# Moving part of the last looked-up pair's stack copy from the Scalar engine to the Vector engine, with its own semaphore

A Trainium2 kernel in raw Bass, reviewed for correctness before it was run.

## The reference

~~~python
import numpy as np
import jax
import jax.numpy as jnp
def _softmax(x, axis=-1):
    return jax.nn.softmax(x, axis=axis)
def _gelu(x):
    return jax.nn.gelu(x, approximate=True)
def _silu(x):
    return jax.nn.silu(x)
def _sigmoid(x):
    return jax.nn.sigmoid(x)
def _layernorm(x, axis=-1, eps=1e-05):
    m = jnp.mean(x, axis=axis, keepdims=True)
    v = jnp.var(x, axis=axis, keepdims=True)
    return (x - m) / jnp.sqrt(v + eps)
def _scatter_add(tgt, idx, src, axis=0):
    return tgt.at[idx].add(src)
def _segment_sum(src, seg, n):
    return jax.ops.segment_sum(src, seg, n)
kernel_name = 'mk_dlrm_tower_d1_rec_r8_43e828'
def setup_inputs(seed: int=0):
    np.random.seed(seed)
    _w = jnp.asarray
    def _rec_inputs():
        import jax
        import jax.numpy as jnp
        _tk = jax.random.key(seed)
        dense_ctx = jax.random.normal(jax.random.fold_in(_tk, 190), (512, 16), jnp.float32)
        ids = jnp.stack([jax.random.randint(jax.random.fold_in(_tk, 200 + f), (512,), 0, v, jnp.int32) for f, v in enumerate([125000, 1000, 1250, 12500, 1250, 12500, 125000, 1250, 1250, 12500, 125000, 125000, 12500, 1000, 12500, 125000, 12500, 12500, 12500, 1250, 12500, 12500, 1250, 125000, 1000, 12500, 12500, 1000, 1000, 12500, 12500, 1000, 1000, 1000, 12500, 1250, 12500, 12500, 1250])], axis=1)
        tbl_0 = 0.05 * jax.random.normal(jax.random.fold_in(_tk, 500 + 0), (125000, 32), jnp.float32)
        tbl_1 = 0.05 * jax.random.normal(jax.random.fold_in(_tk, 500 + 1), (1000, 32), jnp.float32)
        tbl_2 = 0.05 * jax.random.normal(jax.random.fold_in(_tk, 500 + 2), (1250, 32), jnp.float32)
        tbl_3 = 0.05 * jax.random.normal(jax.random.fold_in(_tk, 500 + 3), (12500, 32), jnp.float32)
        tbl_4 = 0.05 * jax.random.normal(jax.random.fold_in(_tk, 500 + 4), (1250, 32), jnp.float32)
        tbl_5 = 0.05 * jax.random.normal(jax.random.fold_in(_tk, 500 + 5), (12500, 32), jnp.float32)
        tbl_6 = 0.05 * jax.random.normal(jax.random.fold_in(_tk, 500 + 6), (125000, 32), jnp.float32)
        tbl_7 = 0.05 * jax.random.normal(jax.random.fold_in(_tk, 500 + 7), (1250, 32), jnp.float32)
        tbl_8 = 0.05 * jax.random.normal(jax.random.fold_in(_tk, 500 + 8), (1250, 32), jnp.float32)
        tbl_9 = 0.05 * jax.random.normal(jax.random.fold_in(_tk, 500 + 9), (12500, 32), jnp.float32)
        tbl_10 = 0.05 * jax.random.normal(jax.random.fold_in(_tk, 500 + 10), (125000, 32), jnp.float32)
        tbl_11 = 0.05 * jax.random.normal(jax.random.fold_in(_tk, 500 + 11), (125000, 32), jnp.float32)
        tbl_12 = 0.05 * jax.random.normal(jax.random.fold_in(_tk, 500 + 12), (12500, 32), jnp.float32)
        tbl_13 = 0.05 * jax.random.normal(jax.random.fold_in(_tk, 500 + 13), (1000, 32), jnp.float32)
        tbl_14 = 0.05 * jax.random.normal(jax.random.fold_in(_tk, 500 + 14), (12500, 32), jnp.float32)
        tbl_15 = 0.05 * jax.random.normal(jax.random.fold_in(_tk, 500 + 15), (125000, 32), jnp.float32)
        tbl_16 = 0.05 * jax.random.normal(jax.random.fold_in(_tk, 500 + 16), (12500, 32), jnp.float32)
        tbl_17 = 0.05 * jax.random.normal(jax.random.fold_in(_tk, 500 + 17), (12500, 32), jnp.float32)
        tbl_18 = 0.05 * jax.random.normal(jax.random.fold_in(_tk, 500 + 18), (12500, 32), jnp.float32)
        tbl_19 = 0.05 * jax.random.normal(jax.random.fold_in(_tk, 500 + 19), (1250, 32), jnp.float32)
        tbl_20 = 0.05 * jax.random.normal(jax.random.fold_in(_tk, 500 + 20), (12500, 32), jnp.float32)
        tbl_21 = 0.05 * jax.random.normal(jax.random.fold_in(_tk, 500 + 21), (12500, 32), jnp.float32)
        tbl_22 = 0.05 * jax.random.normal(jax.random.fold_in(_tk, 500 + 22), (1250, 32), jnp.float32)
        tbl_23 = 0.05 * jax.random.normal(jax.random.fold_in(_tk, 500 + 23), (125000, 32), jnp.float32)
        tbl_24 = 0.05 * jax.random.normal(jax.random.fold_in(_tk, 500 + 24), (1000, 32), jnp.float32)
        tbl_25 = 0.05 * jax.random.normal(jax.random.fold_in(_tk, 500 + 25), (12500, 32), jnp.float32)
        tbl_26 = 0.05 * jax.random.normal(jax.random.fold_in(_tk, 500 + 26), (12500, 32), jnp.float32)
        tbl_27 = 0.05 * jax.random.normal(jax.random.fold_in(_tk, 500 + 27), (1000, 32), jnp.float32)
        tbl_28 = 0.05 * jax.random.normal(jax.random.fold_in(_tk, 500 + 28), (1000, 32), jnp.float32)
        tbl_29 = 0.05 * jax.random.normal(jax.random.fold_in(_tk, 500 + 29), (12500, 32), jnp.float32)
        tbl_30 = 0.05 * jax.random.normal(jax.random.fold_in(_tk, 500 + 30), (12500, 32), jnp.float32)
        tbl_31 = 0.05 * jax.random.normal(jax.random.fold_in(_tk, 500 + 31), (1000, 32), jnp.float32)
        tbl_32 = 0.05 * jax.random.normal(jax.random.fold_in(_tk, 500 + 32), (1000, 32), jnp.float32)
        tbl_33 = 0.05 * jax.random.normal(jax.random.fold_in(_tk, 500 + 33), (1000, 32), jnp.float32)
        tbl_34 = 0.05 * jax.random.normal(jax.random.fold_in(_tk, 500 + 34), (12500, 32), jnp.float32)
        tbl_35 = 0.05 * jax.random.normal(jax.random.fold_in(_tk, 500 + 35), (1250, 32), jnp.float32)
        tbl_36 = 0.05 * jax.random.normal(jax.random.fold_in(_tk, 500 + 36), (12500, 32), jnp.float32)
        tbl_37 = 0.05 * jax.random.normal(jax.random.fold_in(_tk, 500 + 37), (12500, 32), jnp.float32)
        tbl_38 = 0.05 * jax.random.normal(jax.random.fold_in(_tk, 500 + 38), (1250, 32), jnp.float32)
        _rk = jax.random.fold_in(_tk, 7)
        W_top1 = 0.0363456 * jax.random.normal(jax.random.fold_in(_tk, 801), (757, 512), jnp.float32)
        W_top2 = 0.0441942 * jax.random.normal(jax.random.fold_in(_tk, 802), (512, 256), jnp.float32)
        W_top3 = 0.0625 * jax.random.normal(jax.random.fold_in(_tk, 803), (256, 1), jnp.float32)
        b_top1 = jnp.zeros((512,), jnp.float32)
        b_top2 = jnp.zeros((256,), jnp.float32)
        return (dense_ctx, ids, tbl_0, tbl_1, tbl_2, tbl_3, tbl_4, tbl_5, tbl_6, tbl_7, tbl_8, tbl_9, tbl_10, tbl_11, tbl_12, tbl_13, tbl_14, tbl_15, tbl_16, tbl_17, tbl_18, tbl_19, tbl_20, tbl_21, tbl_22, tbl_23, tbl_24, tbl_25, tbl_26, tbl_27, tbl_28, tbl_29, tbl_30, tbl_31, tbl_32, tbl_33, tbl_34, tbl_35, tbl_36, tbl_37, tbl_38, W_top1, b_top1, W_top2, b_top2, W_top3)
    dense_ctx, ids, tbl_0, tbl_1, tbl_2, tbl_3, tbl_4, tbl_5, tbl_6, tbl_7, tbl_8, tbl_9, tbl_10, tbl_11, tbl_12, tbl_13, tbl_14, tbl_15, tbl_16, tbl_17, tbl_18, tbl_19, tbl_20, tbl_21, tbl_22, tbl_23, tbl_24, tbl_25, tbl_26, tbl_27, tbl_28, tbl_29, tbl_30, tbl_31, tbl_32, tbl_33, tbl_34, tbl_35, tbl_36, tbl_37, tbl_38, W_top1, b_top1, W_top2, b_top2, W_top3 = _rec_inputs()
    def _L0_rec_setup():
        import jax, jax.numpy as jnp
        import numpy as np
        F = 39
        def _pair_indices(f):
            row, col = ([], [])
            for i in range(f - 1):
                for j in range(i + 1, f):
                    row.append(i)
                    col.append(j)
            return (np.array(row, np.int32), np.array(col, np.int32))
        ROW, COL = _pair_indices(F)
        key = jax.random.key(seed)
        k1, k2 = jax.random.split(key)
        B, k = (1024, 32)
        P = F * (F - 1) // 2
        inputs = jax.random.normal(k1, (B, F, k), dtype=jnp.float32)
        w = jax.random.normal(k2, (k, P, k), dtype=jnp.float32)
        return {'inputs': inputs, 'w': w}
    _L0_rec_all = _L0_rec_setup()
    _L0_rec_in = {k: v for k, v in _L0_rec_all.items() if k in ('w',)}
    del _L0_rec_all
    return {'dense_ctx': dense_ctx, 'ids': ids, 'tbl_0': tbl_0, 'tbl_1': tbl_1, 'tbl_2': tbl_2, 'tbl_3': tbl_3, 'tbl_4': tbl_4, 'tbl_5': tbl_5, 'tbl_6': tbl_6, 'tbl_7': tbl_7, 'tbl_8': tbl_8, 'tbl_9': tbl_9, 'tbl_10': tbl_10, 'tbl_11': tbl_11, 'tbl_12': tbl_12, 'tbl_13': tbl_13, 'tbl_14': tbl_14, 'tbl_15': tbl_15, 'tbl_16': tbl_16, 'tbl_17': tbl_17, 'tbl_18': tbl_18, 'tbl_19': tbl_19, 'tbl_20': tbl_20, 'tbl_21': tbl_21, 'tbl_22': tbl_22, 'tbl_23': tbl_23, 'tbl_24': tbl_24, 'tbl_25': tbl_25, 'tbl_26': tbl_26, 'tbl_27': tbl_27, 'tbl_28': tbl_28, 'tbl_29': tbl_29, 'tbl_30': tbl_30, 'tbl_31': tbl_31, 'tbl_32': tbl_32, 'tbl_33': tbl_33, 'tbl_34': tbl_34, 'tbl_35': tbl_35, 'tbl_36': tbl_36, 'tbl_37': tbl_37, 'tbl_38': tbl_38, 'W_top1': W_top1, 'b_top1': b_top1, 'W_top2': W_top2, 'b_top2': b_top2, 'W_top3': W_top3, 'L0_rec_w': _L0_rec_in['w']}
def reference(dense_ctx, ids, tbl_0, tbl_1, tbl_2, tbl_3, tbl_4, tbl_5, tbl_6, tbl_7, tbl_8, tbl_9, tbl_10, tbl_11, tbl_12, tbl_13, tbl_14, tbl_15, tbl_16, tbl_17, tbl_18, tbl_19, tbl_20, tbl_21, tbl_22, tbl_23, tbl_24, tbl_25, tbl_26, tbl_27, tbl_28, tbl_29, tbl_30, tbl_31, tbl_32, tbl_33, tbl_34, tbl_35, tbl_36, tbl_37, tbl_38, W_top1, b_top1, W_top2, b_top2, W_top3, L0_rec_w):
    import jax
    import jax.numpy as jnp
    def _L0_rec_ref(inputs, w):
        import jax, jax.numpy as jnp
        import numpy as np
        F = 39
        def _pair_indices(f):
            row, col = ([], [])
            for i in range(f - 1):
                for j in range(i + 1, f):
                    row.append(i)
                    col.append(j)
            return (np.array(row, np.int32), np.array(col, np.int32))
        ROW, COL = _pair_indices(F)
        p = inputs[:, ROW, :]
        q = inputs[:, COL, :]
        return jnp.einsum('bpc,apc,bpa->bp', p, w, q)
    e = jnp.stack([tbl_0[ids[:, 0]], tbl_1[ids[:, 1]], tbl_2[ids[:, 2]], tbl_3[ids[:, 3]], tbl_4[ids[:, 4]], tbl_5[ids[:, 5]], tbl_6[ids[:, 6]], tbl_7[ids[:, 7]], tbl_8[ids[:, 8]], tbl_9[ids[:, 9]], tbl_10[ids[:, 10]], tbl_11[ids[:, 11]], tbl_12[ids[:, 12]], tbl_13[ids[:, 13]], tbl_14[ids[:, 14]], tbl_15[ids[:, 15]], tbl_16[ids[:, 16]], tbl_17[ids[:, 17]], tbl_18[ids[:, 18]], tbl_19[ids[:, 19]], tbl_20[ids[:, 20]], tbl_21[ids[:, 21]], tbl_22[ids[:, 22]], tbl_23[ids[:, 23]], tbl_24[ids[:, 24]], tbl_25[ids[:, 25]], tbl_26[ids[:, 26]], tbl_27[ids[:, 27]], tbl_28[ids[:, 28]], tbl_29[ids[:, 29]], tbl_30[ids[:, 30]], tbl_31[ids[:, 31]], tbl_32[ids[:, 32]], tbl_33[ids[:, 33]], tbl_34[ids[:, 34]], tbl_35[ids[:, 35]], tbl_36[ids[:, 36]], tbl_37[ids[:, 37]], tbl_38[ids[:, 38]]], axis=1)
    z = _L0_rec_ref(e, L0_rec_w)
    z = z.reshape(z.shape[0], -1)
    h = jnp.concatenate([z, dense_ctx], axis=1)
    h = jnp.maximum(h @ W_top1 + b_top1, 0.0)
    h = jnp.maximum(h @ W_top2 + b_top2, 0.0)
    y = h @ W_top3
    return y
_drawn_inputs = setup_inputs
def setup_inputs(seed=0):
    import zlib
    import numpy as np
    out = dict(_drawn_inputs(seed))
    spreads = {'b_top1': (0.0, 0.1), 'b_top2': (0.0, 0.1)}
    factors = {}
    for name, (base, spread) in spreads.items():
        noise = np.random.default_rng([zlib.crc32(name.encode()), seed]).standard_normal(out[name].shape)
        drawn = base * np.exp(spread * noise) if base else spread * noise
        out[name] = jnp.asarray(drawn.astype(out[name].dtype))
    for name, factor in factors.items():
        out[name] = (out[name] * factor).astype(out[name].dtype)
    return out
~~~

## The kernel before

This version passed the check below.

~~~python
import numpy as np
from contextlib import ExitStack
import concourse.bass as bass
import concourse.mybir as mybir
BATCH = 512
ITEMS = 39
DIM = 32
DENSE = 16
HIDDEN1 = 512
HIDDEN2 = 256
LANES = 128
QUAD = 4
BATCH_TILES = BATCH // LANES
BLOCKS = -(-ITEMS // QUAD)
LAST_BLOCK = BLOCKS - 1
LAST = ITEMS - 1
CHUNK_TILES = 16
STAGED = CHUNK_TILES // QUAD
WINDOW = 2 * DIM + QUAD
M1 = HIDDEN1 // LANES
M2 = HIDDEN2 // LANES
def pair_index(i, j):
    return i * (2 * ITEMS - i - 1) // 2 + j - i - 1
def mixed_of(n):
    return n // 2 if n < LAST_BLOCK else LAST_BLOCK // 2
def plan_tiles():
    lower_inside = [(3, {1: 1, 2: 2}), (0, {3: 3}), (1, {0: 0})]
    lower_mixed = (2, {0: 0, 1: 1})
    upper_inside = [(1, {0: 0, 3: 3}), (2, {1: 1}), (3, {2: 2})]
    upper_mixed = (0, {2: 2, 3: 3})
    def moved(n, one):
        return QUAD * n + one[0], {q: QUAD * n + i for q, i in one[1].items()}
    tiles = []
    for j in range(ITEMS):
        n = j // QUAD
        tiles += [(("block", b), [(j, {q: QUAD * b + q for q in range(QUAD)})]) for b in range(n)]
        if j % QUAD == QUAD - 1:
            upper = n % 2 or n == LAST_BLOCK - 1
            inside = upper_inside if upper else lower_inside
            tiles.append((("block", n), [moved(n, one) for one in inside]))
            if n % 2:
                tiles.append((("mixed", mixed_of(n)), [moved(n - 1, lower_mixed), moved(n, upper_mixed)]))
        elif j == LAST - 1:
            tiles.append((("mixed", mixed_of(n)), [moved(n, (1, {0: 0})), moved(n - 1, upper_mixed)]))
        elif j == LAST:
            tiles.append((("block", n), [moved(n, lower_mixed)]))
    return [t for k in range(0, len(tiles), 2) for t in sorted(tiles[k:k + 2], key=lambda t: factor_slot(t[0]))]
def factor_slot(factor):
    kind, k = factor
    return k if kind == "block" else BLOCKS + k % MIXED_SLOTS
MIXED_SLOTS = 2
MIXED = mixed_of(LAST_BLOCK) + 1
TILES = plan_tiles()
N_TILES = len(TILES)
PASSES = [(s, j, pairs) for s, (factor, passes) in enumerate(TILES) for j, pairs in passes]
UNITS = N_TILES // 2
ROUNDS = -(-N_TILES // QUAD)
W_CHUNKS = -(-len(PASSES) // CHUNK_TILES)
W_SLOTS = 2
CHUNK_ROUNDS = DIM // QUAD
Z_CHUNKS = -(-ROUNDS // CHUNK_ROUNDS)
Z_LAST_ROUND = [min(CHUNK_ROUNDS * (c + 1), ROUNDS) - 1 for c in range(Z_CHUNKS)]
DENSE_HALF = DENSE // 2
DENSE_ROW = DIM - DENSE_HALF
assert N_TILES % QUAD == 2 and QUAD * (ROUNDS - 1) <= DIM * (Z_CHUNKS - 1) + DENSE_ROW
PRODUCT_SLOTS = 4
SPLIT_SLOTS = 3
LOOKED_UP = 2 * QUAD
SHORT_ROWS = 1000
TABLE_CHUNKS = 8
CHUNK_ROWS = SHORT_ROWS // TABLE_CHUNKS
HALVES = 2
HALF_CHUNKS = TABLE_CHUNKS // HALVES
ONE_HOT_SLOTS = 4
LAST_LOOKED_UP = (LOOKED_UP - 2, LOOKED_UP - 1)
GATHERED_BLOCK = LOOKED_UP // QUAD
assert CHUNK_ROWS <= LANES and CHUNK_ROWS * TABLE_CHUNKS == SHORT_ROWS
assert {tuple(sorted((i, j))) for s, j, pairs in PASSES for i in pairs.values()} == {
    (i, j) for j in range(ITEMS) for i in range(j)}
def units_before(c):
    return PASSES[min(CHUNK_TILES * (c + 1), len(PASSES)) - 1][0] // 2 + 1
def z_place(s):
    r = s // QUAD
    return r // CHUNK_ROUNDS, s % QUAD, QUAD * (r % CHUNK_ROUNDS)
def first_round(wanted):
    return min(s for s, t in enumerate(TILES) if wanted(t)) // QUAD
LAST_MADE = ("block", GATHERED_BLOCK - 1)
def plan_turns():
    pairs = [(j, j + 1) for j in range(0, LAST - 2, 2)] + [(LAST - 2,), (LAST - 1,), (LAST,)]
    uses = []
    for pair in pairs:
        uses.append((first_round(lambda t: any(j in pair for j, _ in t[1])), ("items", pair)))
    for n in range(GATHERED_BLOCK, BLOCKS):
        uses.append((first_round(lambda t: t[0] == ("block", n) or t[0] == ("mixed", mixed_of(n)) and n * QUAD in
                                 [i - i % QUAD for _, p in t[1] for i in p.values()]), ("block", n)))
    ahead, turns, free = [], [None] * ROUNDS, ROUNDS - 1
    for use, turn in sorted(uses, reverse=True):
        r = min(use - (1 if use < 8 else 2), free)
        if r > 0:
            turns[r], free = turn, r - 1
        else:
            ahead.insert(0, turn)
    place = ahead.index(("items", LAST_LOOKED_UP))
    ahead[place:place] = [("block", n) for n in range(GATHERED_BLOCK - 1)]
    ahead.append(LAST_MADE)
    return ahead, turns
TURNS_AHEAD, TURNS = plan_turns()
assert TURNS[1][0] == "items"
TURN_ORDER = TURNS_AHEAD + [t for t in TURNS if t]
TURN_INDEX = {t: k for k, t in enumerate(TURN_ORDER)}
ITEM_TURN = {j: TURN_INDEX[t] for t in TURN_ORDER if t[0] == "items" for j in t[1]}
ITEM_PAIRS = [t[1] for t in TURN_ORDER if t[0] == "items"]
LAST_TURN_ROUND = max(r for r in range(ROUNDS) if TURNS[r])
IN_TURNING_BANK = [t for t in TURN_ORDER
                   if t != LAST_MADE and (t[0] == "block" or t[1][0] >= LOOKED_UP)]
GATHERED_PAIRS = [pair for pair in ITEM_PAIRS if pair[0] >= LOOKED_UP]
MIXED_UNIT = {t[0][1]: s // 2 for s, t in enumerate(TILES) if t[0][0] == "mixed"}
EARLY_CHUNKS = 2
def first_chunk(m):
    return EARLY_CHUNKS if m >= 2 else 0
def plan_fillers():
    def halves(m, c):
        return [(m, c, None)] if c in (0, first_chunk(m)) else [(m, c, half) for half in range(2)]
    fillers, queue = [None] * ROUNDS, []
    resume = 0
    waiting = [part for c in range(EARLY_CHUNKS, Z_CHUNKS - 1) for part in halves(2, c)]
    for r in range(ROUNDS):
        if r - 2 in Z_LAST_ROUND[:-1]:
            c = Z_LAST_ROUND.index(r - 2)
            queue += [part for m in ((2, 3) if c < EARLY_CHUNKS else (0, 1)) for part in halves(m, c)]
            if c == EARLY_CHUNKS - 1:
                queue += [part for done in range(EARLY_CHUNKS) for m in (0, 1) for part in halves(m, done)]
        if r > LAST_TURN_ROUND and not queue and r - 2 >= Z_LAST_ROUND[waiting[0][1]]:
            queue.append(waiting.pop(0))
        if queue and r >= resume and (not TURNS[r] or TURNS[r][0] == "items"):
            fillers[r] = queue.pop(0)
            if fillers[r] == (3, EARLY_CHUNKS - 1, 1):
                resume = r + 3
    return fillers, queue + waiting
FILLERS, UNFILLED = plan_fillers()
EARLY_ROUND = FILLERS.index((3, EARLY_CHUNKS - 1, 1))
W_CUT_HALVES = [4, 7, 12, 15]
W_HEADS_AHEAD = {0: (0, 1), 2: (2, 3)}
W_CUT_AHEAD = len(W_CUT_HALVES)
W_CUT_ROUND = {2 * (c - W_CUT_AHEAD) + 1: c for c in range(W_CUT_AHEAD, W_CHUNKS)}
def one_hot_index(pair, half, j):
    return HALVES * pair[0] + 2 * half + j - pair[0]
FIRST_PAIRS = sum(kind == "items" for kind, _ in TURNS_AHEAD)
def build(nc, order, dense_t, ids, short_ids, short_tables, table_rows, tables, w_tiles, w1, b1, w2, b2, w3,
          identity, summing, placing, selecting, out):
    f32 = mybir.dt.float32
    f32r = mybir.dt.float32r
    ALU = mybir.AluOpType
    ACT = mybir.ActivationFunctionType
    with ExitStack() as stack:
        def sbuf(name, shape, dtype=f32):
            return stack.enter_context(nc.sbuf_tensor(name, shape, dtype))
        def psum(name, shape):
            return stack.enter_context(nc.psum_tensor(name, shape, f32))
        def sem(name):
            return stack.enter_context(nc.semaphore(name))
        ids_sb = sbuf("ids_sb", [LANES, BATCH_TILES, ITEMS], mybir.dt.int32)
        identity_sb = sbuf("identity_sb", [LANES, LANES])
        identity_r = sbuf("identity_r", [LANES, LANES], f32r)
        summing_sb = sbuf("summing_sb", [LANES, WINDOW])
        placing_sb = sbuf("placing_sb", [DENSE, 2, DIM])
        dense_sb = sbuf("dense_sb", [DENSE, BATCH])
        selecting_sb = sbuf("selecting_sb", [2 * DIM, (2 * QUAD - 1) * DIM])
        selecting_r = sbuf("selecting_r", [2 * DIM, (2 * QUAD - 1) * DIM], f32r)
        table_rows_sb = sbuf("table_rows_sb", [CHUNK_ROWS, TABLE_CHUNKS])
        rows_sb = sbuf("rows_sb", [LANES, BLOCKS - GATHERED_BLOCK, BATCH_TILES, QUAD, DIM])
        split_sb = sbuf("split_sb", [LANES, SPLIT_SLOTS, BATCH_TILES, 2, 2, DIM], f32r)
        stack_sb = sbuf("stack_sb", [LANES, ITEMS, BATCH], f32r)
        factor_sb = sbuf("factor_sb", [LANES, BLOCKS + MIXED_SLOTS, BATCH])
        w_raw = sbuf("w_raw", [LANES, 2, STAGED * LANES])
        w_head = sbuf("w_head", [LANES, 2, STAGED * LANES], f32r)
        w_rest = sbuf("w_rest", [LANES, 2, STAGED * LANES], f32r)
        w_parts = nc.dram_tensor("w_parts", (2, W_CHUNKS, LANES, STAGED * LANES), f32).ap()
        w_sb = sbuf("w_sb", [LANES, W_SLOTS, CHUNK_TILES, LANES], f32r)
        product_sb = sbuf("product_sb", [LANES, PRODUCT_SLOTS, 2, BATCH])
        z_w1_sb = sbuf("z_w1_sb", [LANES, 2 * Z_CHUNKS, BATCH])
        z_sb = z_w1_sb[:, 0:Z_CHUNKS, :]
        w1_sb = z_w1_sb[:, Z_CHUNKS:2 * Z_CHUNKS, :]
        short_ids_sb = z_w1_sb[0:CHUNK_ROWS, 0:LOOKED_UP, :].bitcast(mybir.dt.int32)
        short_raw = z_w1_sb[0:CHUNK_ROWS, LOOKED_UP:LOOKED_UP + LOOKED_UP // 2, :].rearrange(
            "p s (k c d) -> p (s k) c d", k=2, c=TABLE_CHUNKS)
        short_split = stack_sb[0:CHUNK_ROWS, ITEMS - LOOKED_UP:ITEMS, :].rearrange(
            "p s (c k) -> p s c k", c=TABLE_CHUNKS)
        one_hot_at = ITEMS - LOOKED_UP - ONE_HOT_SLOTS * HALF_CHUNKS
        one_hot_sb = stack_sb[0:CHUNK_ROWS, one_hot_at:ITEMS - LOOKED_UP, :].rearrange(
            "p (s c) b -> p s c b", s=ONE_HOT_SLOTS)
        w2_sb = sbuf("w2_sb", [LANES, M1, HIDDEN2])
        w3_sb = sbuf("w3_sb", [LANES, M2])
        b1_sb = sbuf("b1_sb", [LANES, M1])
        b2_sb = sbuf("b2_sb", [LANES, M2])
        early_sb = sbuf("early_sb", [LANES, 2, BATCH])
        rows_flat = rows_sb[:].rearrange("p n t q d -> p (n t q d)")
        hidden1_sb = rows_flat[:, 0:M1 * BATCH].rearrange("p (m b) -> p m b", m=M1)
        hidden2_sb = rows_flat[:, M1 * BATCH:(M1 + M2) * BATCH].rearrange("p (m b) -> p m b", m=M2)
        y_sb = rows_flat[0:1, (M1 + M2) * BATCH:(M1 + M2 + 1) * BATCH]
        u_ps = psum("u_ps", [LANES, 4, BATCH])
        z_ps = psum("z_ps", [LANES, BATCH])
        turn_ps = psum("turn_ps", [LANES, BATCH])
        hidden_ps = psum("hidden_ps", [LANES, 2, BATCH])
        ending = 2 * ((UNITS - 1) % 2)
        free = 2 - ending
        hidden1_ps = [hidden_ps[:, 0, :], hidden_ps[:, 1, :], turn_ps[:], u_ps[:, free, :]]
        hidden2_ps = [u_ps[:, free + 1, :], u_ps[:, ending, :]]
        y_ps = u_ps[0:1, ending + 1, :]
        ids_loaded = sem("ids_loaded")
        constants_loaded = sem("constants_loaded")
        CONSTANT_LOADS = 3 * 16
        constants_rounded = sem("constants_rounded")
        table_rows_loaded = sem("table_rows_loaded")
        short_tables_loaded = [sem(f"short_tables_loaded_{p}") for p in range(2)]
        short_ids_loaded = [sem(f"short_ids_loaded_{p}") for p in range(LOOKED_UP // 2)]
        one_hots_made = sem("one_hots_made")
        one_hots_used = sem("one_hots_used")
        w1_loaded = sem("w1_loaded")
        tail_loaded = sem("tail_loaded")
        gathered = {j: sem(f"gathered_{j}") for j in range(LOOKED_UP, ITEMS)}
        heads_cut = sem("heads_cut")
        rests_cut = sem("rests_cut")
        turned = sem("turned")
        lifted = sem("lifted")
        mixed_made = sem("mixed_made")
        w_loaded = [sem(f"w_loaded_{s}") for s in range(2)]
        w_heads_cut = sem("w_heads_cut")
        w_rests_cut = sem("w_rests_cut")
        w_stored = [sem(f"w_stored_{s}") for s in range(2)]
        w_spread = [sem(f"w_spread_{s}") for s in range(W_SLOTS)]
        u_made = sem("u_made")
        multiplied = sem("multiplied")
        summed = sem("summed")
        z_kept = sem("z_kept")
        last_block_cleared = sem("last_block_cleared")
        early_made = sem("early_made")
        early_kept = sem("early_kept")
        hidden1_made = sem("hidden1_made")
        hidden1_summed = sem("hidden1_summed")
        hidden1_kept = sem("hidden1_kept")
        hidden2_made = sem("hidden2_made")
        hidden2_kept = sem("hidden2_kept")
        y_made = sem("y_made")
        y_kept = sem("y_kept")
        stored = sem("stored")
        TAIL_LOADS = 6 * 16
        block = stack.enter_context(nc.Block())
        def pair_rows(pair):
            q = pair[0] % QUAD
            return rows_sb[:, pair[0] // QUAD - GATHERED_BLOCK, :, q:q + len(pair), :]
        def looked_up(pair):
            return pair[0] < LOOKED_UP
        def block_ps(n):
            return hidden_ps[:, 0, :] if ("block", n) == LAST_MADE else turn_ps[:]
        def look_up_ps(j):
            return u_ps[0:2 * DIM, j % 4, :]
        def split_slot(pair):
            return split_sb[:, GATHERED_PAIRS.index(pair) % SPLIT_SLOTS, :, 0:len(pair)]
        @block.gpsimd
        def _(pool):
            pool.wait_ge(ids_loaded, 16)
            for j in range(LOOKED_UP, ITEMS):
                for t in range(BATCH_TILES):
                    pool.indirect_dma_start(
                        rows_sb[:, j // QUAD - GATHERED_BLOCK, t, j % QUAD, :], None, tables[j],
                        bass.IndirectOffsetOnAxis(ap=ids_sb[:, t, order[j]:order[j] + 1], axis=0),
                    ).then_inc(gathered[j], 16)
        @block.sync
        def _(sp):
            def load_short_ids(p):
                sp.dma_start(short_ids_sb[:, 2 * p:2 * p + 2, :],
                             short_ids[2 * p:2 * p + 2, :].partition_broadcast(CHUNK_ROWS)
                             ).then_inc(short_ids_loaded[p], 16)
            def load_short_tables(k, first, end):
                sp.dma_start(short_raw[:, first:end],
                             short_tables[first:end].rearrange("s (p c) d -> p s c d", c=TABLE_CHUNKS)
                             ).then_inc(short_tables_loaded[k], 16)
            sp.dma_start(ids_sb[:], ids.rearrange("(t p) f -> p t f", p=LANES)).then_inc(ids_loaded, 16)
            load_short_ids(0)
            sp.dma_start(table_rows_sb[:], table_rows).then_inc(table_rows_loaded, 16)
            load_short_tables(0, 0, 2)
            for c in range(2):
                sp.dma_start(w_raw[:, c, :], w_tiles[c]).then_inc(w_loaded[c], 16)
            load_short_ids(1)
            load_short_tables(1, 2, LOOKED_UP)
            for constant_sb, constant in ((identity_sb, identity), (selecting_sb, selecting), (summing_sb, summing)):
                sp.dma_start(constant_sb[:], constant).then_inc(constants_loaded, 16)
            for p in range(2, LOOKED_UP // 2):
                load_short_ids(p)
            def store_parts(c):
                sp.wait_ge(w_heads_cut, c + 1)
                sp.dma_start(w_parts[0, c], w_head[:, c % 2, :].bitcast(f32)).then_inc(w_stored[c % 2], 16)
                sp.wait_ge(w_rests_cut, c + 1)
                sp.dma_start(w_parts[1, c], w_rest[:, c % 2, :].bitcast(f32)).then_inc(w_stored[c % 2], 16)
                if c + 2 < W_CHUNKS:
                    sp.dma_start(w_raw[:, c % 2, :], w_tiles[c + 2]).then_inc(w_loaded[c % 2], 16)
            def spread(c):
                sp.wait_ge(w_stored[c % 2], 32 * (c // 2 + 1))
                if c >= W_SLOTS:
                    sp.wait_ge(u_made, units_before(c - W_SLOTS))
                for copy in range(QUAD):
                    sp.dma_start(
                        w_sb[DIM * copy:DIM * (copy + 1), c % W_SLOTS, :, :].bitcast(f32)
                        .rearrange("a (g t) m -> a g (t m)", g=QUAD),
                        w_parts[copy // 2, c].rearrange("(g a) m -> a g m", g=QUAD),
                    ).then_inc(w_spread[c % W_SLOTS], 16)
            for c in range(W_SLOTS):
                store_parts(c)
                spread(c)
            for c in range(W_SLOTS, W_CUT_AHEAD):
                store_parts(c)
            sp.dma_start(w2_sb[:], w2.rearrange("(m p) n -> p m n", p=LANES)).then_inc(tail_loaded, 16)
            sp.dma_start(w3_sb[:], w3).then_inc(tail_loaded, 16)
            sp.dma_start(b1_sb[:], b1).then_inc(tail_loaded, 16)
            sp.dma_start(b2_sb[:], b2).then_inc(tail_loaded, 16)
            sp.dma_start(dense_sb[:], dense_t).then_inc(tail_loaded, 16)
            sp.dma_start(placing_sb[:], placing).then_inc(tail_loaded, 16)
            sp.wait_ge(one_hots_made, LOOKED_UP * HALVES)
            sp.dma_start(w1_sb, w1.rearrange("c p n -> p c n")).then_inc(w1_loaded, 16)
            spread_round = {c: (units_before(c - W_SLOTS) - 1) // 2 for c in range(W_SLOTS, W_CHUNKS)}
            for r in range(ROUNDS):
                if r in W_CUT_ROUND:
                    store_parts(W_CUT_ROUND[r])
                for c in range(W_SLOTS, W_CHUNKS):
                    if spread_round[c] == r:
                        spread(c)
            sp.wait_ge(y_kept, 1)
            sp.dma_start(out, y_sb).then_inc(stored, 16)
            sp.wait_ge(stored, 16)
        @block.scalar
        def _(act):
            def cut_w_heads(c):
                act.wait_ge(w_loaded[c % 2], 16 * (c // 2 + 1))
                if c >= 2:
                    act.wait_ge(w_stored[c % 2], 32 * (c // 2))
                act.activation(w_head[:, c % 2, :], w_raw[:, c % 2, :], ACT.Copy).then_inc(w_heads_cut, 1)
            def cut_item_heads(turn):
                pair = turn[1]
                p = ITEM_PAIRS.index(pair)
                if looked_up(pair):
                    act.wait_ge(short_tables_loaded[min(pair[0], 1)], 16)
                    act.activation(short_split[:, pair[0]:pair[-1] + 1, :, 0:DIM],
                                   short_raw[:, pair[0]:pair[-1] + 1], ACT.Copy).then_inc(heads_cut, 1)
                    return
                g = GATHERED_PAIRS.index(pair)
                if g >= SPLIT_SLOTS:
                    act.wait_ge(turned, TURN_INDEX["items", GATHERED_PAIRS[g - SPLIT_SLOTS]] + 1)
                for j in pair:
                    act.wait_ge(gathered[j], 16 * BATCH_TILES)
                act.activation(split_slot(pair)[:, :, :, 0, :], pair_rows(pair), ACT.Copy).then_inc(heads_cut, 1)
            def lift(turn):
                kind, k = turn
                act.wait_ge(turned, TURN_INDEX[turn] + 1)
                if kind == "items" and looked_up(k):
                    for j in k:
                        for low in (0, 2 * DIM):
                            last = act.activation(stack_sb[low:low + 2 * DIM, j, :], look_up_ps(j), ACT.Copy)
                    last.then_inc(lifted, 1)
                elif kind == "items":
                    for i, j in enumerate(k):
                        for low in (0, 2 * DIM):
                            last = act.activation(stack_sb[low:low + 2 * DIM, j, :],
                                                  turn_ps[2 * DIM * i:2 * DIM * (i + 1), :], ACT.Copy)
                    last.then_inc(lifted, 1)
                elif k < LAST_BLOCK:
                    act.activation(factor_sb[:, k, :], block_ps(k), ACT.Copy).then_inc(lifted, 1)
                else:
                    act.activation(factor_sb[0:2 * DIM, k, :], turn_ps[0:2 * DIM, :],
                                   ACT.Copy).then_inc(lifted, 1)
            def mix(m):
                lower, upper = (2 * m, 2 * m + 1) if 2 * m + 1 < LAST_BLOCK else (LAST_BLOCK, 2 * m)
                act.wait_ge(lifted, max(TURN_INDEX["block", n] for n in (lower, upper)) + 1)
                if m >= MIXED_SLOTS:
                    act.wait_ge(multiplied, MIXED_UNIT[m - MIXED_SLOTS] + 1)
                for low, n in ((0, lower), (2 * DIM, upper)):
                    last = act.activation(factor_sb[low:low + 2 * DIM, factor_slot(("mixed", m)), :],
                                          factor_sb[low:low + 2 * DIM, n, :], ACT.Copy)
                last.then_inc(mixed_made, 1)
            def keep_z(c):
                act.wait_ge(summed, Z_LAST_ROUND[c] + 1)
                act.activation(z_sb[:, c, :], z_ps[:], ACT.Copy).then_inc(z_kept, 1)
            def lift_and_mix(turn):
                lift(turn)
                if turn[0] == "block" and turn[1] % 2:
                    mix(mixed_of(turn[1]))
            for pair in ITEM_PAIRS[:2]:
                cut_item_heads(("items", pair))
            for turn in TURNS_AHEAD:
                if turn[0] == "items":
                    p = ITEM_PAIRS.index(turn[1])
                    for c in W_HEADS_AHEAD.get(p, ()):
                        cut_w_heads(c)
                    if p == 0:
                        act.wait_ge(constants_loaded, CONSTANT_LOADS)
                        act.activation(identity_r[:], identity_sb[:], ACT.Copy).then_inc(constants_rounded, 1)
                        act.activation(selecting_r[:], selecting_sb[:], ACT.Copy).then_inc(constants_rounded, 1)
                    if p + 2 <= FIRST_PAIRS:
                        cut_item_heads(("items", ITEM_PAIRS[p + 2]))
                lift_and_mix(turn)
            for r in range(ROUNDS):
                if r + 1 in W_CUT_ROUND:
                    cut_w_heads(W_CUT_ROUND[r + 1])
                if 0 < r < ROUNDS - 1 and TURNS[r + 1] and TURNS[r + 1][0] == "items":
                    cut_item_heads(TURNS[r + 1])
                if TURNS[r]:
                    lift_and_mix(TURNS[r])
                if r - 1 in Z_LAST_ROUND:
                    keep_z(Z_LAST_ROUND.index(r - 1))
                if r - 1 == EARLY_ROUND:
                    act.wait_ge(early_made, 2)
                    act.activation(early_sb[:], hidden_ps[:], ACT.Copy).then_inc(early_kept, 1)
            keep_z(Z_CHUNKS - 1)
            act.wait_ge(tail_loaded, TAIL_LOADS)
            for m in range(M1):
                if m < 2:
                    act.wait_ge(hidden1_made, m + 1)
                    source = hidden1_ps[m]
                else:
                    act.wait_ge(hidden1_summed, m - 1)
                    source = hidden1_sb[:, m, :]
                act.activation(hidden1_sb[:, m, :], source, ACT.Relu,
                               bias=b1_sb[:, m:m + 1]).then_inc(hidden1_kept, 1)
            for m in range(M2):
                act.wait_ge(hidden2_made, m + 1)
                act.activation(hidden2_sb[:, m, :], hidden2_ps[m], ACT.Relu,
                               bias=b2_sb[:, m:m + 1]).then_inc(hidden2_kept, 1)
            act.wait_ge(y_made, 1)
            act.activation(y_sb, y_ps, ACT.Copy).then_inc(y_kept, 1)
        @block.vector
        def _(dve):
            dve.memset(factor_sb[2 * DIM:LANES, LAST_BLOCK, :], 0.0).then_inc(last_block_cleared, 1)
            def cut_w_rests(c):
                dve.wait_ge(w_heads_cut, c + 1)
                dve.tensor_tensor(w_rest[:, c % 2, :], w_raw[:, c % 2, :], w_head[:, c % 2, :].bitcast(f32),
                                  ALU.subtract).then_inc(w_rests_cut, 1)
            def cut_item_rests(turn):
                pair = turn[1]
                dve.wait_ge(heads_cut, ITEM_PAIRS.index(pair) + 1)
                if looked_up(pair):
                    part = short_split[:, pair[0]:pair[-1] + 1]
                    dve.tensor_tensor(part[:, :, :, DIM:2 * DIM], short_raw[:, pair[0]:pair[-1] + 1],
                                      part[:, :, :, 0:DIM].bitcast(f32), ALU.subtract).then_inc(rests_cut, 1)
                    return
                slot = split_slot(pair)
                dve.tensor_tensor(slot[:, :, :, 1, :], pair_rows(pair), slot[:, :, :, 0, :].bitcast(f32),
                                  ALU.subtract).then_inc(rests_cut, 1)
            def multiply(k):
                factors = [TILES[s][0] for s in (2 * k, 2 * k + 1)]
                low, high = (factor_slot(f) for f in factors)
                if low == high:
                    factor = factor_sb[:, low:low + 1, :].broadcast_to([LANES, 2, BATCH])
                else:
                    factor = factor_sb[:, low:high + 1:high - low, :]
                dve.wait_ge(u_made, k + 1)
                for f in factors:
                    if f[0] == "block":
                        dve.wait_ge(lifted, TURN_INDEX[f] + 1)
                    else:
                        dve.wait_ge(mixed_made, f[1] + 1)
                    if f == ("block", LAST_BLOCK):
                        dve.wait_ge(last_block_cleared, 1)
                if k >= PRODUCT_SLOTS:
                    dve.wait_ge(summed, (k - PRODUCT_SLOTS) // 2 + 1)
                half = 2 * (k % 2)
                dve.tensor_tensor(product_sb[:, k % PRODUCT_SLOTS, :, :], u_ps[:, half:half + 2, :],
                                  factor, ALU.mult).then_inc(multiplied, 1)
            def make_one_hots(j, half, n):
                before = n - ONE_HOT_SLOTS
                p, place = divmod(before, 2 * HALVES)
                if before >= 0 and place < 2 * HALVES - 1:
                    dve.wait_ge(one_hots_used, (2 * HALVES - 1) * p + place + 1)
                elif before >= 0:
                    dve.wait_ge(turned, TURN_INDEX["items", (2 * p, 2 * p + 1)] + 1)
                for k in range(HALF_CHUNKS):
                    c = HALF_CHUNKS * half + k
                    last = dve.tensor_scalar(one_hot_sb[:, n % ONE_HOT_SLOTS, k, :], short_ids_sb[:, j, :],
                                             table_rows_sb[:, c:c + 1], None, ALU.is_equal)
                last.then_inc(one_hots_made, 1)
            dve.wait_ge(table_rows_loaded, 16)
            for pair in ITEM_PAIRS[:FIRST_PAIRS]:
                if not looked_up(pair):
                    cut_item_rests(("items", pair))
                    continue
                dve.wait_ge(short_ids_loaded[pair[0] // 2], 16)
                for half in range(HALVES):
                    for j in pair:
                        n = one_hot_index(pair, half, j)
                        make_one_hots(j, half, n)
                        if n % (2 * HALVES) == 0:
                            cut_item_rests(("items", pair))
                        if n in W_CUT_HALVES:
                            cut_w_rests(W_CUT_HALVES.index(n))
            for r in range(ROUNDS):
                multiply(2 * r)
                if r + 1 < ROUNDS and TURNS[r + 1] and TURNS[r + 1][0] == "items":
                    cut_item_rests(TURNS[r + 1])
                if r in W_CUT_ROUND:
                    cut_w_rests(W_CUT_ROUND[r])
                if 2 * r + 1 < UNITS:
                    multiply(2 * r + 1)
            dve.wait_ge(early_kept, 1)
            for m in (2, 3):
                dve.wait_ge(hidden1_made, m + 1)
                dve.tensor_tensor(hidden1_sb[:, m, :], hidden1_ps[m], early_sb[:, m - 2, :],
                                  ALU.add).then_inc(hidden1_summed, 1)
        @block.tensor
        def _(pe):
            def turn(what):
                kind, k = what
                look_up = kind == "items" and looked_up(k)
                if look_up and k[0] >= 4:
                    pe.wait_ge(lifted, TURN_INDEX["items", (k[0] - 4, k[1] - 4)] + 1)
                elif what in IN_TURNING_BANK[1:]:
                    pe.wait_ge(lifted, TURN_INDEX[IN_TURNING_BANK[IN_TURNING_BANK.index(what) - 1]] + 1)
                if kind == "items" and looked_up(k):
                    pe.wait_ge(rests_cut, ITEM_PAIRS.index(k) + 1)
                    for half in range(HALVES):
                        if k == LAST_LOOKED_UP and half:
                            pe.wait_ge(lifted, TURN_INDEX["items", (LOOKED_UP - 4, LOOKED_UP - 3)] + 1)
                            contract(0)
                        for i, j in enumerate(k):
                            n = one_hot_index(k, half, j)
                            pe.wait_ge(one_hots_made, n + 1)
                            for m in range(HALF_CHUNKS):
                                c = HALF_CHUNKS * half + m
                                last = nc.tensor.matmul(
                                    look_up_ps(j),
                                    short_split[:, j, c, :],
                                    one_hot_sb[:, n % ONE_HOT_SLOTS, m, :],
                                    start=c == 0, stop=c == TABLE_CHUNKS - 1)
                            if (half, i) != (HALVES - 1, 1):
                                last.then_inc(one_hots_used, 1)
                elif kind == "items":
                    pe.wait_ge(rests_cut, ITEM_PAIRS.index(k) + 1)
                    for t in range(BATCH_TILES):
                        source = split_slot(k)[:, t]
                        last = nc.tensor.matmul(turn_ps[0:2 * DIM * len(k), LANES * t:LANES * (t + 1)],
                                                source.rearrange("p i h d -> p (i h d)"), identity_r[:],
                                                start=True, stop=True)
                elif k < GATHERED_BLOCK:
                    if k == 0:
                        pe.wait_ge(constants_loaded, CONSTANT_LOADS)
                        pe.wait_ge(constants_rounded, 2)
                    pe.wait_ge(lifted, max(ITEM_TURN[j] for j in range(QUAD * k, QUAD * (k + 1))) + 1)
                    for q in range(QUAD):
                        last = nc.tensor.matmul(block_ps(k), selecting_r[:, DIM * (QUAD - 1 - q):DIM * (2 * QUAD - 1 - q)],
                                                stack_sb[0:2 * DIM, QUAD * k + q, :],
                                                start=q == 0, stop=q == QUAD - 1)
                else:
                    items = QUAD if k < LAST_BLOCK else 2
                    for j in range(QUAD * k, QUAD * k + items):
                        pe.wait_ge(gathered[j], 16 * BATCH_TILES)
                    for t in range(BATCH_TILES):
                        last = nc.tensor.transpose(turn_ps[0:items * DIM, LANES * t:LANES * (t + 1)],
                                                   rows_sb[:, k - GATHERED_BLOCK, t, 0:items, :].rearrange("p q d -> p (q d)"),
                                                   identity_sb[:])
                last.then_inc(turned, 1)
            first_pass = [0]
            for _, passes in TILES:
                first_pass.append(first_pass[-1] + len(passes))
            def contract(k):
                if k >= 2:
                    pe.wait_ge(multiplied, k - 1)
                for s in (2 * k, 2 * k + 1):
                    passes = TILES[s][1]
                    for n, (j, _) in enumerate(passes):
                        c, slot = divmod(first_pass[s] + n, CHUNK_TILES)
                        if slot == 0:
                            pe.wait_ge(w_spread[c % W_SLOTS], 16 * QUAD * (c // W_SLOTS + 1))
                        pe.wait_ge(lifted, ITEM_TURN[j] + 1)
                        last = nc.tensor.matmul(u_ps[:, s % 4, :], w_sb[:, c % W_SLOTS, slot, :],
                                                stack_sb[:, j, :],
                                                start=n == 0, stop=n == len(passes) - 1)
                last.then_inc(u_made, 1)
            def place_dense():
                pe.wait_ge(tail_loaded, TAIL_LOADS)
                pe.wait_ge(z_kept, Z_CHUNKS - 1)
                for half in range(2):
                    group = QUAD - 2 + half
                    nc.tensor.matmul(z_ps[DIM * group:DIM * (group + 1), :], placing_sb[:, half, :], dense_sb[:],
                                     start=True, stop=False, tile_position=(0, DIM * group))
            def add_up(r):
                tiles = range(QUAD * r, min(QUAD * (r + 1), N_TILES))
                pe.wait_ge(multiplied, tiles[-1] // 2 + 1)
                for s in tiles:
                    chunk, group, row = z_place(s)
                    if row == 0 and chunk:
                        pe.wait_ge(z_kept, chunk)
                    dense = chunk == Z_CHUNKS - 1 and group >= QUAD - 2
                    last = nc.tensor.matmul(
                        z_ps[DIM * group:DIM * (group + 1), :],
                        summing_sb[:, DIM - row:2 * DIM - row],
                        product_sb[:, (s // 2) % PRODUCT_SLOTS, s % 2, :],
                        start=row == 0 and not dense, stop=s + QUAD >= N_TILES or z_place(s + QUAD)[0] > chunk,
                        tile_position=(0, DIM * group))
                last.then_inc(summed, 1)
            def layer1(m, c, half=None):
                batch = slice(0, BATCH) if half is None else slice(BATCH // 2 * half, BATCH // 2 * (half + 1))
                pe.wait_ge(w1_loaded, 16)
                pe.wait_ge(z_kept, c + 1)
                early = m >= 2 and c < EARLY_CHUNKS
                if m == 2 and not early:
                    pe.wait_ge(lifted, len(TURN_ORDER))
                if m < 2:
                    pe.wait_ge(early_kept, 1)
                bank = hidden_ps[:, m - 2, :] if early else hidden1_ps[m]
                stop = c == Z_CHUNKS - 1 or early and c == EARLY_CHUNKS - 1 and half == 1
                last = nc.tensor.matmul(bank[:, batch], w1_sb[:, c, LANES * m:LANES * (m + 1)], z_sb[:, c, batch],
                                        start=c == (0 if early else first_chunk(m)), stop=stop)
                if stop:
                    last.then_inc(early_made if early else hidden1_made, 1)
            for what in TURNS_AHEAD:
                if what == LAST_MADE:
                    pe.wait_ge(lifted, TURN_INDEX["items", LAST_LOOKED_UP] + 1)
                    contract(1)
                turn(what)
            for r in range(ROUNDS):
                if r:
                    contract(2 * r)
                if TURNS[r]:
                    turn(TURNS[r])
                if FILLERS[r]:
                    layer1(*FILLERS[r])
                if 0 < r < UNITS // 2:
                    contract(2 * r + 1)
                if r - 2 == Z_LAST_ROUND[-2]:
                    place_dense()
                if r:
                    add_up(r - 1)
            pe.wait_ge(multiplied, UNITS - 1)
            layer1(3, EARLY_CHUNKS)
            add_up(ROUNDS - 1)
            for m, c, half in UNFILLED:
                layer1(m, c, half)
            for c in range(EARLY_CHUNKS + 1, Z_CHUNKS - 1):
                layer1(3, c)
            for m in range(M1):
                layer1(m, Z_CHUNKS - 1)
            for m in range(M1):
                pe.wait_ge(hidden1_kept, m + 1)
                for n in range(M2):
                    last = nc.tensor.matmul(hidden2_ps[n], w2_sb[:, m, LANES * n:LANES * (n + 1)],
                                            hidden1_sb[:, m, :], start=m == 0, stop=m == M1 - 1)
                    if m == M1 - 1:
                        last.then_inc(hidden2_made, 1)
            for n in range(M2):
                pe.wait_ge(hidden2_kept, n + 1)
                last = nc.tensor.matmul(y_ps, w3_sb[:, n:n + 1], hidden2_sb[:, n, :],
                                        start=n == 0, stop=n == M2 - 1)
            last.then_inc(y_made, 1)
def pair_of(order, i, j):
    return pair_index(min(order[i], order[j]), max(order[i], order[j])), order[i] < order[j]
def lay_out_w(w, order):
    flat = np.zeros((DIM, W_CHUNKS * CHUNK_TILES, QUAD, DIM), w.dtype)
    for k, (s, j, pairs) in enumerate(PASSES):
        for q, i in pairs.items():
            index, earlier = pair_of(order, i, j)
            flat[:, k, q, :] = w[:, index, :] if earlier else w[:, index, :].T
    flat = flat.reshape(DIM, W_CHUNKS, QUAD, STAGED * LANES)
    return np.ascontiguousarray(flat.transpose(1, 2, 0, 3).reshape(W_CHUNKS, LANES, STAGED * LANES))
def lay_out_w1(w1, order):
    rows = np.zeros((Z_CHUNKS, LANES, HIDDEN1), w1.dtype)
    for s, j, pairs in PASSES:
        chunk, group, row = z_place(s)
        for q, i in pairs.items():
            rows[chunk, DIM * group + row + q] = w1[pair_of(order, i, j)[0]]
    for half in range(2):
        start = DIM * (QUAD - 2 + half) + DENSE_ROW
        rows[-1, start:start + DENSE_HALF] = w1[ITEMS * (ITEMS - 1) // 2 + DENSE_HALF * half:][:DENSE_HALF]
    return rows
def kernel(**inputs):
    import concourse.bacc as bacc
    from concourse.bass_utils import run_bass_kernel_spmd
    given = {k: np.asarray(v) for k, v in inputs.items()}
    order = sorted(range(ITEMS), key=lambda f: given[f"tbl_{f}"].shape[0])
    short = order[:LOOKED_UP]
    assert all(given[f"tbl_{f}"].shape[0] == SHORT_ROWS for f in short)
    selecting = np.zeros((2 * DIM, (2 * QUAD - 1) * DIM), np.float32)
    for part in range(2):
        selecting[DIM * part:DIM * (part + 1), DIM * (QUAD - 1):DIM * QUAD] = np.eye(DIM)
    summing = np.zeros((LANES, WINDOW), np.float32)
    for q in range(QUAD):
        summing[DIM * q:DIM * (q + 1), DIM + q] = 1.0
    placing = np.zeros((DENSE, 2, DIM), np.float32)
    for k in range(DENSE):
        placing[k, k // DENSE_HALF, DENSE_ROW + k % DENSE_HALF] = 1.0
    arrays = {
        "dense_t": np.ascontiguousarray(given["dense_ctx"].T),
        "ids": given["ids"],
        "short_ids": np.ascontiguousarray(given["ids"][:, short].T),
        "short_tables": np.stack([given[f"tbl_{f}"] for f in short]),
        "table_rows": np.arange(SHORT_ROWS, dtype=np.float32).reshape(CHUNK_ROWS, TABLE_CHUNKS),
        "w_tiles": lay_out_w(given["L0_rec_w"], order),
        "w1": lay_out_w1(given["W_top1"], order),
        "b1": np.ascontiguousarray(given["b_top1"].reshape(M1, LANES).T),
        "w2": given["W_top2"],
        "b2": np.ascontiguousarray(given["b_top2"].reshape(M2, LANES).T),
        "w3": np.ascontiguousarray(given["W_top3"].reshape(M2, LANES).T),
        "identity": np.eye(LANES, dtype=np.float32),
        "summing": summing,
        "placing": placing,
        "selecting": selecting,
    }
    arrays.update({f"tbl_{f}": given[f"tbl_{f}"] for f in order[LOOKED_UP:]})
    nc = bacc.Bacc("TRN2", target_bir_lowering=False, num_devices=1)
    aps = {name: nc.dram_tensor(f"in_{name}", a.shape, mybir.dt.from_np(a.dtype), kind="ExternalInput").ap()
           for name, a in arrays.items()}
    out = nc.dram_tensor("out_y", (1, BATCH), mybir.dt.float32, kind="ExternalOutput").ap()
    tables = {j: aps.pop(f"tbl_{order[j]}") for j in range(LOOKED_UP, ITEMS)}
    build(nc, order=order, tables=tables, out=out, **aps)
    run = run_bass_kernel_spmd(nc, [{f"in_{name}": a for name, a in arrays.items()}], core_ids=[0])
    return run.results[0]["out_y"].reshape(BATCH, 1)
~~~

## The change

Item 7, the second item of the last looked-up pair, is now copied from PSUM into both halves of `stack_sb` by the Vector engine, while the Scalar engine keeps only item 6. The Vector copies come just after `multiply(0)`, so the two engines drain two banks side by side and the tensor engine can start `contract(1)` sooner. A new semaphore, `last_stack_made`, tells the tensor engine that item 7 is in place and that its bank is free.

~~~diff
--- before.py
+++ after.py
@@ -222,8 +222,9 @@
         heads_cut = sem("heads_cut")
         rests_cut = sem("rests_cut")
         turned = sem("turned")
         lifted = sem("lifted")
+        last_stack_made = sem("last_stack_made")
         mixed_made = sem("mixed_made")
         w_loaded = [sem(f"w_loaded_{s}") for s in range(2)]
         w_heads_cut = sem("w_heads_cut")
         w_rests_cut = sem("w_rests_cut")
@@ -352,9 +353,9 @@
             def lift(turn):
                 kind, k = turn
                 act.wait_ge(turned, TURN_INDEX[turn] + 1)
                 if kind == "items" and looked_up(k):
-                    for j in k:
+                    for j in k[:1] if k == LAST_LOOKED_UP else k:
                         for low in (0, 2 * DIM):
                             last = act.activation(stack_sb[low:low + 2 * DIM, j, :], look_up_ps(j), ACT.Copy)
                     last.then_inc(lifted, 1)
                 elif kind == "items":
@@ -492,8 +493,14 @@
                         if n in W_CUT_HALVES:
                             cut_w_rests(W_CUT_HALVES.index(n))
             for r in range(ROUNDS):
                 multiply(2 * r)
+                if r == 0:
+                    dve.wait_ge(turned, TURN_INDEX["items", LAST_LOOKED_UP] + 1)
+                    for low in (0, 2 * DIM):
+                        last = dve.tensor_copy(stack_sb[low:low + 2 * DIM, LOOKED_UP - 1, :],
+                                               look_up_ps(LOOKED_UP - 1))
+                    last.then_inc(last_stack_made, 1)
                 if r + 1 < ROUNDS and TURNS[r + 1] and TURNS[r + 1][0] == "items":
                     cut_item_rests(TURNS[r + 1])
                 if r in W_CUT_ROUND:
                     cut_w_rests(W_CUT_ROUND[r])
@@ -612,8 +619,9 @@
                     last.then_inc(early_made if early else hidden1_made, 1)
             for what in TURNS_AHEAD:
                 if what == LAST_MADE:
                     pe.wait_ge(lifted, TURN_INDEX["items", LAST_LOOKED_UP] + 1)
+                    pe.wait_ge(last_stack_made, 1)
                     contract(1)
                 turn(what)
             for r in range(ROUNDS):
                 if r:
~~~

## The check

The check is the build for the chip, then a run in the instruction-level simulator with its race detector on. The run must end, and the outputs must be finite and agree with the reference within bounds. The ways it can end:

A. it passes
B. a data race: two accesses to the same memory (SBUF, PSUM or DRAM) that nothing orders, a PSUM bank conflict among them
C. a semaphore race: a wait that different increments can meet, or an increment or clear that is not ordered with a wait and can change what the wait sees
D. deadlock or hang: instructions wait on each other for ever, whether the build finds the cycle, the simulator stops, or the run times out
E. NaN or inf turns up in an output or on the way
F. wrong values: finite, but they differ from the reference by more than the check allows
G. a read of memory that was never written or still holds another tile's data, or an access out of bounds
H. the build refuses the kernel: no space, an operand or instruction that the hardware rules do not allow, or a check of the builder such as low-precision accumulation
I. the chip stops the program with an error

## The review, before the run

The constants give `TURNS_AHEAD` = items (0,1), (2,3), (4,5), block 0, items (6,7), items (8,9), block 1. The turn of (6,7) has index 4. The first tiles are s0 (items 3, 0, 1), s1 (4), s2 (5), s3 (6), s4 (7), s5 (5, 6, 7).

**PSUM bank 3, `u_ps[0:64, 3, :]`.**
- The tensor engine writes item 7 there in turn (6,7). The last matmul of that turn is item 7, half 1, and it carries `last.then_inc(turned, 1)`.
- The Vector engine reads after `dve.wait_ge(turned, TURN_INDEX["items", LAST_LOOKED_UP] + 1)`, which is turned >= 5. The accumulation is complete by then.
- The next writer of the bank is `contract(1)` (s3 goes to bank 3), and it stands behind `pe.wait_ge(last_stack_made, 1)`.
- Turn (8,9), which runs between the two, writes only `turn_ps`.
- The Scalar engine reads item 6 from bank 2 meanwhile, a different bank. That read is still gated by the `lifted` wait before `contract(1)`.

**`stack_sb[:, 7, :]`.** This deserves the least trust, because `lifted` >= 5 no longer covers item 7 and its readers still use `ITEM_TURN[7]`.
- `contract(0)`, which runs inside turn (6,7), reads items 3, 0, 1 and 4 only.
- `contract(1)` reads 5 and 6. Item 7 is first read by block 1's turn, then by `contract(2)`.
- All of these follow the `last_stack_made` wait in the tensor engine's program, and that engine issues in order.
- No other engine reads the slot. `one_hot_sb` covers slots 15–30 and `short_split` 31–38, so slot 7 has no alias.
- Both halves (`low` 0 and 64) are written. The increment sits on the second copy, as the kernel already does with the four `tensor_scalar` calls of `make_one_hots`.

**Deadlock.**
- Vector's new wait needs turn (6,7) to finish. That turn needs 16 one-hots, four `rests_cut` and `contract(0)`.
- The one-hots and rests are produced before the round loop. `contract(0)` needs the first w chunk, whose rests are cut at one-hot 4.
- `multiply(0)` needs `u_made` 1 and block 0 lifted, both reached without the new semaphore.
- The tensor engine's new wait needs only `multiply(0)` and the two copies.
- Turn (8,9) needs its rests, cut in the `FIRST_PAIRS` loop. `contract(1)` precedes `multiply(1)`. No cycle.

**Counts.** `lift` still increments `lifted` once for (6,7), so every later `TURN_INDEX + 1` holds. `last_stack_made` gets one increment (only at `r == 0`) and has one wait. One more semaphore leaves the total far below the 256 on the core, of which some are reserved.

**Python.** `for j in k[:1] if k == LAST_LOOKED_UP else k` parses as a conditional iterable. `last` is set before its use in both engines. `look_up_ps` is in scope.

**Operand rules.** The copy has one PSUM input at partition 0 and an SBUF output at 0 or 64, 64 partitions each. The skill's VectorE page restricts two SBUF inputs in different quadrants; this instruction has none. The Scalar engine used the same partition shift. The output is f32r, which the Vector engine already writes with `tensor_tensor` and `tensor_scalar`.

**Numerics.** The PSUM values are an f32r head or rest times a one-hot 1.0 plus zeros. They are already f32r values, so rounding in the copy cannot matter. All 64 rows of the bank are written before the read.

**Later use of the banks.** `multiply(1)` reads banks 2 and 3 after `u_made` 2, so it sees `contract(1)`'s output. Layer-2 and output reuse of `u_ps` is unchanged.

What remains is a builder rule on `tensor_copy` into f32r, or a race-detector view of an access not traced here.

A 93%, B 2%, C 1%, D 1%, E 0.3%, F 0.8%, G 0.4%, H 1.3%, I 0.2%

Forecast: A

## The result

The version passed the check.

## An earlier try

An earlier version of this change failed with a data race:

~~~text
PsumBankConflict: PSUM bank conflict (core 0): PE WRITE(u_ps) and the earlier DVE READ(u_ps) both use PSUM bank 3, partitions 0-31, and nothing orders them: the earlier instruction is DVE instruction #77 and engine PE is only synchronized with DVE instructions through #74. Two engines may not access one 2048-byte PSUM bank within the same 32-partition quadrant at the same time, reads included and whether or not their bytes overlap (here partitions 0-63 on DVE and 0-127 on PE): the bank is one single-ported RAM per partition and the hardware does not arbitrate. On trn2 the NEFF runs to completion and NRT reports TRAINIUM_NC_ERROR_TYPE_PSUM_COLLISION (NRT_EXEC_COMPLETED_WITH_ERR, code 1004), a colliding read can return corrupted data and a colliding Activation or DVE write is mostly dropped; measured for every pairing of a PE write, an Activation read or write and a DVE read or write in one block, clean across quadrants and across banks. Order the two with a semaphore wait, or put them on different banks. (neuron-cc's scheduler fences such pairs, in a pass concourse does not run; Tile serializes the accesses to each PSUM bank.)
[cut]
~~~

From that version to this one:

~~~diff
--- before.py
+++ after.py
@@ -620,8 +620,8 @@
             for what in TURNS_AHEAD:
                 if what == LAST_MADE:
                     pe.wait_ge(lifted, TURN_INDEX["items", LAST_LOOKED_UP] + 1)
+                    pe.wait_ge(last_stack_made, 1)
                     contract(1)
-                    pe.wait_ge(last_stack_made, 1)
                 turn(what)
             for r in range(ROUNDS):
                 if r:
~~~

## Which parts matter

Each of these was run through the same check:

- the change without its part at lines 496 to 496 (from `if r + 1 < ROUNDS and TURNS[r + 1] and TURNS[r + 1][0] == "items":`) of the kernel before: deadlocked ("DeadlockException: Deadlock detected! / simulate(): machine quiescent with 8 timeline(s) still parked — deadlock: /   core 0 I-1614: parked on SemWait { wait: SyncWait { sync_type: semaphore, id: 149, ant_name: Some("last_stack_made"), wait_mode: sem_ge_imm, wait_value: Some(1), wait_reg: None }, receive_overhead_ns: 12 }")
- the change without its part at lines 616 to 616 (from `contract(1)`) of the kernel before: failed with a data race ("PsumBankConflict: PSUM bank conflict (core 0): PE WRITE(u_ps) and the earlier DVE READ(u_ps) both use PSUM bank 3, partitions 0-31, and nothing orders them: the earlier instruction is DVE instruction #77 and engine PE is only synchronized with DVE instructions through #74. Two engines may not access one 2048-byte PSUM bank within the same 32-partition quadrant at the same time, reads included and whether or not their bytes overlap (here partitions 0-63 on DVE and 0-127 on PE): the bank is one single-ported RAM per partition and the hardware does not arbi")

## Why

**PSUM bank 3 decides the outcome.** Item 7's looked-up rows stand in `u_ps[0:64, 3, :]`, because `look_up_ps` takes `j % 4`. The Vector engine now reads that bank. The next writer is `contract(1)`, whose tile s3 goes to `u_ps[:, s % 4, :]`, again bank 3. `contract` waits for `multiplied` only under `if k >= 2:`, so nothing inside it orders the write after the copies. Of this pair's two reads, the older `lifted` wait now covers the Scalar engine's read of bank 2 and not the Vector engine's read of bank 3. The single line that closes the gap is `pe.wait_ge(last_stack_made, 1)` before `contract(1)`.

Two runs show this. The earlier try had the same wait one line later, after `contract(1)`, and failed on bank 3. The change with the wait left out failed with the same report.

The report's numbers fit the program. Counting Vector compute instructions from 1, there are 1 `memset`, 64 one-hot `tensor_scalar` calls, 4 looked-up rests, 4 weight rests and the rests of (8,9), 74 in all. `multiply(0)` is then #75 and the copies are #76 and #77. The tensor engine's last wait on Vector before `contract(1)` was `rests_cut` in turn (8,9), which is #74.

**The start of the copies.** The wait on `turned` for `LAST_LOOKED_UP` is met only when the last matmul of that turn completes. That matmul is item 7, half 1, so the sum in bank 3 is whole. A target one lower would have been met by block 0's turn, and nothing would then have ordered the copies after the half 1 matmuls of item 7 (not run).

**`stack_sb[:, 7, :]`.** `lifted` no longer vouches for item 7, yet block 1's turn and later `contract` calls still wait on `ITEM_TURN`. They are safe because the tensor engine has already passed the `last_stack_made` wait. The earlier try also waited before block 1's turn, the first reader of item 7. That order therefore protected the stack slot but not the bank.

**Deadlock.**
- In the tensor engine's code the order is turn (6,7), turn (8,9), the new wait, `contract(1)`.
- In the Vector engine's code it is `multiply(0)`, the copies with the increment, `multiply(1)`.
- The tensor engine waits for the copies. They need turn (6,7), and `multiply(0)` ahead of them needs `contract(0)` and block 0. All of these stand earlier in the tensor engine's code.
- `multiply(1)` needs `u_made` 2 from `contract(1)`. Copies placed after `multiply(1)` would therefore close a cycle (not run).
- With the Vector part left out, no increment of `last_stack_made` remains. The simulator reported a timeline parked on that semaphore at value 1.

**Counts.** `lift` still increments `lifted` once for (6,7), now after item 6 alone, so the later `TURN_INDEX` targets hold. `last_stack_made` has one increment, at `r == 0`, and one wait.

**Values.** Both halves, 0 and 64, are written from the same 64 PSUM rows. Those rows are f32r heads and rests selected by a one-hot, so the copy into f32r loses nothing.

**Not settled.** No run leaves the Scalar engine's part as it was, so two engines copying item 7 was not tried. No timing is shown, so whether `contract(1)` starts sooner is open.

## On a chip

The pass rests on simulated ordering, and no chip run is shown. `last_stack_made` is attached only to the second copy, so the first must also have landed when it fires. The skill's VectorE page supports that with a model in which an instruction whose output starts in another quadrant (partition 64 after 0) is held until earlier Vector instructions finish.

## The review in hindsight

The forecast was right. The deciding step was to name the next writer of bank 3 and the line in front of it: "The next writer of the bank is `contract(1)` (s3 goes to bank 3), and it stands behind `pe.wait_ge(last_stack_made, 1)`." The earlier try and the run without that wait both failed exactly there. The deadlock paragraph also placed the copies correctly, noting that "`contract(1)` precedes `multiply(1)`".

The weak point is the ranking, not a false statement. The review gave `stack_sb[:, 7, :]` the least trust, although its first reader, block 1's turn, comes after `contract(1)` and so has more slack. The bank is reused first, and `if k >= 2:` shows that `contract(1)` has no `multiplied` wait to fall back on. Saying that the new wait is the only guard between the copies and the bank's next write, and that it must come before `contract(1)` rather than merely before block 1, would have pointed at the line that matters most.

## What to carry to other kernels

When a PSUM read moves to another engine, the old engine's semaphore no longer covers that read. Find the next access to the bank, within the same 32-partition quadrant, by any other engine, reads included, and check that a wait that covers the moved read, such as one on the new semaphore, stands before it, not only before the first reader of the copied data. Check that the new increment comes ahead of any wait on its engine that depends on what the waiter does after the new wait. The skill's PSUM page says the hardware neither arbitrates nor stalls such a bank conflict, so for the bank a wait placed after that access counts as no wait.
